# A change to a kernel

A Trainium2 kernel in raw Bass. Each change is traced through the code before it is run; then its result is given, and at the end why.

## The inputs

From the reference program:

~~~python
kernel_name = 'mk_conv_preact_d2_conv_nchw512_1294a0'
~~~

The reference program's inputs, by name, type and shape:

~~~text
x: float32 [2, 512, 64, 64]
L0_conv_ln_w: float32 [512]
L0_conv_ln_b: float32 [512]
L0_conv_in_proj_w: float32 [2048, 512]
L0_conv_conv_w: float32 [1024, 4]
L0_conv_conv_b: float32 [1024]
L0_conv_x_proj_w: float32 [64, 1024]
L0_conv_dt_proj_w: float32 [1024, 32]
L0_conv_dt_proj_b: float32 [1024]
L0_conv_A_log: float32 [1024, 16]
L0_conv_D_skip: float32 [1024]
L0_conv_out_proj_w: float32 [512, 1024]
L1_conv_m: float32 [1024, 512]
~~~

## The kernel

This version passes the check below. Parts that the changes do not touch are left out, as marked.

~~~python
from contextlib import ExitStack
import concourse.bass as bass
from concourse import mybir
F32 = mybir.dt.float32
F32R = mybir.dt.float32r
U32 = mybir.dt.uint32
ALU = mybir.AluOpType
ACT = mybir.ActivationFunctionType
AXX = mybir.AxisListType.X
P = 128
NB = 2
L = 64 * 64
T = 512
NJ = L // T
NG = NB * NJ
# ... lines 16 to 18 left out
KD = DI // P
NS = 16
# ... lines 21 to 30 left out
DELTA, DU, U, Z = range(4)
# ... lines 32 to 34 left out
    def sb(self, name, shape, dt=F32):
        return self.ctx.enter_context(self.nc.sbuf_tensor(f"{self.tag}_{name}", shape, dt))
    def ps(self, name, shape, dt=F32):
        return self.ctx.enter_context(self.nc.psum_tensor(f"{self.tag}_{name}", shape, dt))
    def sem(self, name):
        return self.ctx.enter_context(self.nc.semaphore(f"{self.tag}_{name}"))
# ... lines 41 to 44 left out
def group_params(nc, tag, keep, stats, scale, shift, early=()):
# ... lines 46 to 53 left out
        ps = w.ps("ps", [P, 2, T])
# ... lines 55 to 91 left out
def setup(nc, keep, d):
    with ExitStack() as ctx:
# ... lines 94 to 139 left out
        def _(pe):
            pe.wait_ge(norm_w, 32)
            pe.wait_ge(weights, 16)
            for m in range(2 * KD):
                for k in range(KC):
                    last = nc.tensor.matmul(bias_ps[:, m:m + 1], wf[:, k, m * P:(m + 1) * P], lnb[:, k:k + 1],
# ... lines 146 to 148 left out
        def _(dve):
# ... lines 150 to 157 left out
            with dve.Fori(0, NB * KC // 4) as i:
                for s in range(4):
                    dve.wait_ge(x_tile[s], 16 * i + 16)
                    for j in range(NJ):
                        last = nc.vector.bn_stats(keep.stats[:, 4 * i + s, j, :], xt[:, s, j * T:(j + 1) * T])
# ... lines 163 to 169 left out
def front(nc, keep, d):
    RING = 4
    ORDER = [("x", 0)] + [("d", m) for m in range(4)] + [("z", 0), ("x", 1), ("z", 1), ("x", 2), ("z", 2)]
    ORDER += [("d", m) for m in range(4, KD)] + [(what, m) for m in range(3, KD) for what in "xz"]
    AT = {what: i for i, what in enumerate(ORDER)}
# ... lines 175 to 178 left out
    with ExitStack() as ctx:
# ... lines 180 to 188 left out
        delta = w.sb("delta", [P, KD, T])
        du = w.sb("du", [P, KD, T])
# ... lines 191 to 193 left out
        half = w.sb("half", [P, 2, T])
# ... lines 195 to 320 left out
        def _(act):
# ... lines 322 to 361 left out
            def exp(g, h):
                rows = slice(4 * h, 4 * h + 4)
                act.wait_ge(s_ab, KD * g + KD + 4 * h + 4)
                nc.scalar.activation(e[:, rows, :], e[:, rows, :], ACT.Exp, scale=-1.0).then_inc(s_e, 1)
            def log(g, h):
                rows = slice(4 * h, 4 * h + 4)
# ... lines 368 to 409 left out
            act.sem_inc(s_out, KD)
            act.sem_inc(s_u, 2)
            act.sem_inc(s_z, 4)
            act.sem_inc(s_dt, 1)
            act.sem_inc(s_ab, KD)
# ... lines 415 to 425 left out
        def _(pe):
            def mean(g):
                pe.wait_ge(s_pre, 2 * g + 1)
                pe.wait_ge(s_rs, g + 1)
                nc.tensor.matmul(st_ps[:], keep.mean_w[:], half[:, 0, :], start=True, stop=True).then_inc(s_mu, 1)
            def var(g):
                pe.wait_ge(s_pre, 2 * g + 2)
                nc.tensor.matmul(st_ps[:], keep.mean_w[:], half[:, 0, :], start=True, stop=True).then_inc(s_var, 1)
            def bank_free(g, kind, m, lacks=()):
                at = AT[kind, m] - RING
# ... lines 436 to 439 left out
                past, n = ORDER[at]
# ... lines 441 to 448 left out
            def project(g, kind, m, first=False):
                col = (m if kind == "x" else KD + m) * P
                bank_free(g, kind, m, NO_DT if first else ())
                for k in range(KC):
                    if (kind, m) == ("x", 0):
                        pe.wait_ge(s_xh, KC * g + k + 1)
                        pe.wait_ge(s_xl, KC * g + k + 1)
                    last = split_matmul(nc, mm[:, AT[kind, m] % RING, :], [part[:, k, col:col + P] for part in keep.w_in],
                                        [part[:, k, :] for part in xn], k == 0, k == KC - 1)
                last.then_inc(s_mm, 5 if first and (kind, m) in (("z", 0), ("z", 2)) else 1)
# ... lines 459 to 465 left out
            def project_x(g):
                pe.wait_ge(s_dt, g + 1)
                for m in range(KD):
                    pe.wait_ge(s_u, KD * g + m + 1 + 2)
                    last = nc.tensor.matmul(xd_ps[:], keep.w_xp[:, m, :], u[:, m, :], start=(m == 0), stop=(m == KD - 1))
                last.then_inc(s_xd, 1)
            def main(b, j, after, first):
# ... lines 473 to 479 left out
                project(g, "z", 0, first)
                project(g, "x", 1, first)
                project(g, "z", 1, first)
                project(g, "x", 2, first)
                if after(1):
                    mean(g + 1)
                project(g, "z", 2, first)
                if not first:
                    project_dt(g - 1, 4, KD)
                for m in range(3, KD):
                    project(g, "x", m, first)
                    project(g, "z", m, first)
                    if m == 4 and after(1):
                        var(g + 1)
            pe.sem_inc(s_var, 1)
# ... lines 495 to 502 left out
        def _(dve):
# ... lines 504 to 509 left out
            dve.sem_inc(s_rs, 1)
            dve.sem_inc(s_rl, KD)
            dve.sem_inc(s_cv, 4)
            def over_blocks(t):
                return t[:].rearrange("p (k t) -> p k t", k=1).broadcast_to([P, KC, T])
            def add_blocks(t, n):
                nc.vector.tensor_tensor(half[:], t[:, 0:2, :], t[:, 2:4, :], ALU.add).then_inc(s_half, 1)
                dve.wait_ge(s_half, n + 1)
                nc.vector.tensor_tensor(half[:, 0, :], half[:, 0, :], half[:, 1, :], ALU.add).then_inc(s_pre, 1)
            def norm_v(b, g):
                dve.wait_ge(s_x, 16 * g + 16)
                for k in range(KC):
                    c = b * KC + k
                    nc.vector.tensor_scalar(v[:, k, :], v[:, k, :], keep.scale[:, c:c + 1], keep.shift[:, c:c + 1],
                                            ALU.mult, ALU.add).then_inc(s_v, 1)
# ... lines 525 to 537 left out
            def normalise(g):
                dve.wait_ge(s_rs, g + 2)
                nc.vector.tensor_tensor(v[:], v[:], over_blocks(rs), ALU.mult).then_inc(s_xn, 1)
            def split(g, before=None):
                dve.wait_ge(s_xn, g + 1)
                if before is not None:
                    dve.wait_ge(s_mm, count(before, "z", KD - 1))
# ... lines 545 to 550 left out
            def conv(g, m):
# ... lines 552 to 556 left out
                nc.vector.tensor_scalar(acc[:, m % 2, :], xr[:, slot, 0:T], keep.conv_w[:, m, 0:1],
                                        keep.conv_b[:, m:m + 1], ALU.mult, ALU.add).then_inc(s_cs, 1)
                for i in range(1, TAPS):
                    dve.wait_ge(s_cs, 3 * n + i)
                    last = nc.vector.scalar_tensor_tensor(acc[:, m % 2, :], xr[:, slot, i:i + T], keep.conv_w[:, m, i:i + 1],
                                                          acc[:, m % 2, :], ALU.mult, ALU.add)
                    last.then_inc(s_cs if i < TAPS - 1 else s_cv, 1)
            def positive(g, m):
# ... lines 565 to 568 left out
                nc.vector.tensor_scalar(delta[:, m, :], mm[:, AT["d", m] % RING, :], 0.0, None, ALU.max).then_inc(s_rl, 1)
            def rounded(g, h):
                dve.wait_ge(s_e, 2 * g + h + 1)
                dve.wait_ge(s_c1, KD * g + 4 * h + 4)
                nc.vector.tensor_scalar(r[:], e[:, 4 * h:4 * h + 4, :], 1.0, -1.0, ALU.add, ALU.add).then_inc(s_r, 1)
            def main(b, j, after, first):
                g = b * NJ + j
# ... lines 576 to 598 left out
                    invert(g + 1)
                conv(g, 5)
                if after(1):
                    normalise(g + 1)
                conv(g, 6)
                conv(g, 7)
                if after(1):
                    split(g + 1, g)
            norm_v(0, 0)
            add_values(0)
            centre(0)
            add_squares(0)
            invert(0)
            normalise(0)
            split(0)
            chunks(dve, main)
            for m in range(KD):
                positive(NG - 1, m)
            rounded(NG - 1, 0)
            rounded(NG - 1, 1)
def scan(nc, keep, d):
# ... lines 620 to 663 stand in the diff
        s_dut = w.sem("dut_kept")
        s_bt = w.sem("b_turned")
# ... lines 666 to 698 stand in the diff
            for b in range(NB):
                if before:
                    before(b)
                body(b, 0, 0, [(b - 1, NJ - 1), (b - 1, NJ - 2)] if b else [], True)
                body(b, 1, 1, [(b, 0), (b - 1, NJ - 1)] if b else [(b, 0)], True)
                with eng.Fori(1, NJ // 2 - (b == NB - 1)) as jj:
                    for u in range(2):
                        j = 2 * jj + u
                        body(b, j, u, [(b, j - 1), (b, j - 2)], True)
                if b == NB - 1:
                    body(b, NJ - 2, 0, [(b, NJ - 3), (b, NJ - 4)], True)
# ... lines 710 to 725 stand in the diff
                    sp.dma_start(c_rep[HALF * c:HALF * c + HALF, 2 * q:2 * q + 2],
                                 rows[c].broadcast_to([HALF, 2, T])).then_inc(s_c[q], 16)
# ... lines 728 to 738 stand in the diff
                sp.dma_start(x_res[:, m % 2, :], x_view[b, j][:, m, :]).then_inc(s_x[m % 2], 16)
            def x1_out(g, m):
                sp.wait_ge(s_res, KC * g + m + 1)
                sp.dma_start(d.x1[g][:, m, :], x_res[:, m % 2, :]).then_inc(st_x1[m % 2], 16)
            def body(b, j, u, past, more):
# ... lines 744 to 767 stand in the diff
                        x_in(*past[0], 1)
                    if i in (3, 5) and past:
                        x1_out(g - 1, (i - 3) // 2)
                        x_in(*past[0], (i + 1) // 2)
# ... lines 772 to 792 stand in the diff
            x1_out(NG - 1, 0)
            x_in(NB - 1, NJ - 1, 2)
            x1_out(NG - 1, 1)
            x_in(NB - 1, NJ - 1, 3)
            x1_out(NG - 1, 2)
            x1_out(NG - 1, 3)
            for s in st_x1:
# ... lines 800 to 1075 stand in the diff
                nc.vector.bn_stats(keep.stats[:, b * KC + m, j, :], x_res[:, m % 2, :]).then_inc(s_res, 1)
            def body(b, j, u, past, more):
                g = b * NJ + j
# ... lines 1079 to 1098 stand in the diff
            for m in range(KC):
                statistics(NB - 1, NJ - 1, m)
            dve.wait_ge(s_res, KC * NG)
def memory_setup(nc, keep, d):
    with ExitStack() as ctx:
        w = Place(nc, ctx, "ms")
        mn = w.sb("mn", [P, KK, DIM])
        sq = w.sb("sq", [P, DIM])
        norm = w.sb("norm", [P, KK])
        tr = w.ps("tr", [P, 4, T])
        s_sq = w.sem("squares")
        s_root = w.sem("root")
        step = w.sem("step")
        s_mn = w.sem("scaled")
        s_tr = w.sem("transposed")
        s_hi = w.sem("high")
        s_lo = w.sem("low")
        block = ctx.enter_context(nc.Block())
        HALVES = [(c, f) for c in range(KC) for f in range(KM // T)]
        PER = T // P
        @block.scalar
        def _(act):
# ... lines 1121 to 1127 left out
            for n, (c, f) in enumerate(HALVES):
                act.wait_ge(s_tr, n + 1)
                nc.scalar.activation(keep.mt[0][:, c, f * T:(f + 1) * T], tr[:, n % 4, :], ACT.Copy).then_inc(s_hi, 1)
        @block.tensor
        def _(pe):
            pe.sem_inc(s_lo, 4)
            pe.wait_ge(s_mn, KK)
            for n, (c, f) in enumerate(HALVES):
                pe.wait_ge(s_lo, n + 1)
                for i in range(PER):
                    last = nc.tensor.transpose(tr[:, n % 4, i * P:(i + 1) * P], mn[:, f * PER + i, c * P:(c + 1) * P],
                                               keep.ident[:])
                last.then_inc(s_tr, 1)
        @block.vector
        def _(dve):
# ... lines 1143 to 1147 left out
            for k in range(KK):
                nc.vector.tensor_scalar(mn[:, k, :], keep.m[:, k, :], norm[:, k:k + 1], None, ALU.mult).then_inc(s_mn, 1)
            for n, (c, f) in enumerate(HALVES):
                cols = slice(f * T, (f + 1) * T)
# ... lines 1152 to 1156 left out
def assign(nc, keep, d):
    SUMS = (0, 2, 4, 6, KK)
    TT = T // P
    with ExitStack() as ctx:
# ... lines 1161 to 1177 left out
        sc_ps = w.ps("sc_ps", [P, 2, KM])
        tr_ps = w.ps("tr_ps", [P, 2, T])
        sum_ps = w.ps("sum_ps", [P, 2, T])
# ... lines 1181 to 1209 left out
        def chunks(eng, main):
            def pair(b, i, fixed):
                for u in range(2):
                    g = b * NJ + 2 * i + u
                    if fixed:
                        main(g, u, g // 2, lambda n: (g + n) // NJ if g + n < NG else None, g == 0)
                    else:
                        main(g, u, b * (NJ // 2) + i, lambda n: b, False)
            for b in range(NB):
# ... lines 1219 to 1221 left out
                with eng.Fori(head, NJ // 2 - 1) as i:
                    pair(b, i, False)
                pair(b, NJ // 2 - 1, True)
        @block.sync
        def _(sp):
# ... lines 1227 to 1238 left out
            for u in range(2):
                sp.sem_inc(st_e[u], 16)
# ... lines 1241 to 1245 left out
        def _(pool):
            nc.gpsimd.memset(keep.count[:], 0.0).then_inc(s_zc, 1)
            pool.wait_ge(s_zc, 1)
            def main(g, u, i, after, first):
                for s in range(TT):
# ... lines 1251 to 1253 left out
                    nc.gpsimd.tensor_tensor(keep.count[:], keep.count[:], oh[:, u, s, :].bitcast(F32),
                                            ALU.add).then_inc(s_ct, 1)
            pool.sem_inc(s_ct, TT + 1)
# ... lines 1257 to 1259 left out
        def _(act):
            def norm_v(b, g):
                act.wait_ge(s_x, 16 * g + 16)
                for k in range(KC):
                    c = b * KC + k
                    last = nc.scalar.activation(v[:, k, :], v[:, k, :], ACT.Identity,
                                                bias=keep.shift[:, c:c + 1], scale=keep.scale[:, c:c + 1])
                last.then_inc(s_v, 1)
            def split(g):
                act.wait_ge(s_v, g + 1)
                act.wait_ge(s_sc, TT * g + 1)
                nc.scalar.activation(vp[0][:], v[:], ACT.Copy).then_inc(s_vh, 1)
            def tokens(g, u, s):
# ... lines 1273 to 1275 left out
                nc.scalar.activation(xt[0][:, u, s, :], tr_ps[:, s % 2, :], ACT.Copy).then_inc(s_xh, 1)
                act.wait_ge(s_ss, TT * g + s + 1)
                nc.scalar.activation(sq[:], tr_ps[:, s % 2, :], ACT.Square, accum_out=ss[:, s:s + 1]).then_inc(s_ss, 1)
            def exp(g, s):
# ... lines 1280 to 1282 left out
                nc.scalar.activation(e[:, s % 2, :], sc_ps[:, s % 2, :], ACT.Exp, bias=nb[:, s:s + 1],
                                     scale=rn[:, s:s + 1], accum_out=es[:, s:s + 1]).then_inc(s_ex, 1)
            def turned(g, u, i, s):
                if s == 0:
                    act.wait_ge(st_e[u], 16 * i + 16)
                for f in range(2):
                    act.wait_ge(s_tt, 2 * TT * g + 2 * s + f + 1 + 2 * TT)
                    nc.scalar.activation(et[:, u, 4 * f:4 * f + 4, s * P:(s + 1) * P],
                                         tr_ps[:, f, :].rearrange("p (k t) -> p k t", t=P), ACT.Copy).then_inc(s_et, 1)
# ... lines 1292 to 1315 left out
        def _(pe):
            def turn_tokens(g, s):
# ... lines 1318 to 1321 left out
                for k in range(KC):
                    last = nc.tensor.transpose(tr_ps[:, s % 2, k * P:(k + 1) * P], v[:, k, s * P:(s + 1) * P],
                                               keep.ident[:])
                last.then_inc(s_vt, 1)
            def turn_exp(g, s, tokens_before=None):
                pe.wait_ge(s_en, TT * g + s + 1)
                for f in range(2):
# ... lines 1329 to 1331 left out
                    for i in range(4):
                        k = 4 * f + i
                        last = nc.tensor.transpose(tr_ps[:, f, i * P:(i + 1) * P], e[:, s % 2, k * P:(k + 1) * P],
                                                   keep.ident[:])
                    last.then_inc(s_tt, 1)
            def sums(g, u, k):
# ... lines 1338 to 1340 left out
                for s in range(TT):
                    for part in xt:
                        last = nc.tensor.matmul(sum_ps[:, k % 2, :], oh[:, u, s, k * P:(k + 1) * P], part[:, u, s, :],
                                                start=(s == 0 and part is xt[0]), stop=(s == TT - 1 and part is xt[1]))
                last.then_inc(s_sp, 1)
            def main(g, u, i, after, first):
# ... lines 1347 to 1351 left out
                for s in range(TT):
# ... lines 1353 to 1355 left out
                    for f in range(KM // T):
                        cols = slice(f * T, (f + 1) * T)
                        for k in range(KC):
                            last = split_matmul(nc, sc_ps[:, s % 2, cols], [t[:, k, s * P:(s + 1) * P] for t in vp],
# ... lines 1360 to 1381 left out
        def _(dve):
# ... lines 1383 to 1425 left out
            def add(g, k):
# ... lines 1427 to 1446 left out
def readout(nc, keep, d):
    with ExitStack() as ctx:
# ... lines 1449 to 1455 left out
        o_ps = w.ps("o_ps", [P, 2, KC, T])
# ... lines 1457 to 1468 left out
        s_st = [w.sem(f"out_stored{i}") for i in range(2)]
# ... lines 1470 to 1506 left out
        def _(pe):
            pe.sem_inc(s_o, 2 * KC)
            pe.wait_ge(s_one, 1)
            for k in range(KK):
                last = nc.tensor.matmul(o_ps[:, 0, 0, k:k + 1], keep.count[:, k * P:(k + 1) * P], ones[:],
# ... lines 1512 to 1514 left out
            def body(g, u, i):
                pe.wait_ge(s_eh, g + 1)
                pe.wait_ge(s_el, g + 3)
                for m in range(KC):
                    pe.wait_ge(s_r, KC * g + m + 1)
                    for k in range(KK):
                        last = split_matmul(nc, o_ps[:, u, m, :], [t[:, k, m * P:(m + 1) * P] for t in nm],
# ... lines 1522 to 1562 left out
def program(nc, d):
    d.spill = nc.dram_tensor("spill", (NG, P, KD, 4, T), F32).ap()
    d.bc = nc.dram_tensor("bc", (NG, 2 * NS, T), F32).ap()
    d.x1 = nc.dram_tensor("x1", (NG, P, KC, T), F32).ap()
    d.soft = nc.dram_tensor("soft", (NG, P, KK, T), F32).ap()
    keep = Names()
    with ExitStack() as all_phases:
        w = Place(nc, all_phases, "keep")
        keep.ident = w.sb("ident", [P, P])
        keep.gavg = w.sb("gavg", [P, P])
        keep.gn_eps = w.sb("gn_eps", [P, 1])
        keep.stats = w.sb("stats", [P, NB * KC, NJ, 6])
        keep.scale = w.sb("scale", [P, NB * KC])
        keep.shift = w.sb("shift", [P, NB * KC])
# ... lines 1577 to 1579 left out
            keep.dskip = w.sb("dskip", [P, KD])
# ... lines 1581 to 1583 left out
                keep.b_in = w.sb("b_in", [P, 2 * KD])
# ... lines 1585 to 1621 left out
    rows = lambda t: t.reshape(-1, P, *t.shape[1:]).swapaxes(0, 1)
# ... lines 1623 to 1655 left out
~~~

## The check

Each version is built for the chip and then run in the instruction-level simulator with its race detector on. The run must end, and the outputs must be finite and agree with the reference within bounds. A version can fail by a data race, a semaphore race, a deadlock, NaN or inf, wrong values, a read of memory that it has not written, or a refusal by the build. The simulator fills memory that was never written with NaN and refuses most reads of bytes that still belong to an earlier tile.

## Change 1, to the kernel above

~~~diff
--- before.py
+++ after.py
@@ -620,44 +620,38 @@
     HALF = P // 2
     PAIRS = 8
     SCANS = 2 * PAIRS
+    ALL = KD * PAIRS
     BLOCKS = NG * KD
-    BY_PE = (0, 2)
-    BY_POOL = (1, 3)
-    FILLED = (0, 1, 4, 5)
-    IN_PLACE = (3, 7)
-    POOLED = (0, 1, 2, 4, 5, 6)
-    SLOT = (0, 1, 2, 0, 1, 2, 1, 2)
-    TURNED = 0
-    NDIAG = 4 * len(BY_PE) * 4
+    SLOT = [n % 3 for n in range(ALL - 1)] + [1]
+    PAST = [ALL - 4 - ALL, ALL - 1 - ALL, ALL - 2 - ALL] + [n - 3 for n in range(3, ALL - 1)] + [ALL - 3]
+    NDIAG = 4 * NS
+    AHEAD = 3
     with ExitStack() as ctx:
         w = Place(nc, ctx, "sc")
-        b_rep = w.sb("b_rep", [P, len(BY_POOL), 2, T])
         c_rep = w.sb("c_rep", [P, NS // 2, T])
         b_row = w.sb("b_row", [NS, T])
         b_col = w.sb("b_col", [P, 4, NS])
-        diag = w.sb("diag", [P, 2, 4 * len(BY_PE), 4, HALF])
+        diag = w.sb("diag", [P, 2, NS, 4, HALF])
         fold = w.sb("fold", [P, HALF])
-        dd = w.sb("dd", [P, 2, 2, 2, T])
-        uz = w.sb("uz", [P, 2, 2, T])
+        delta = w.sb("delta", [P, 2, 2, T])
+        duz = w.sb("duz", [P, 4, 3, T])
         dut = w.sb("dut", [P, 2, 4, P])
-        da = w.sb("da", [P, len(FILLED), 2, T])
-        dbu = w.sb("dbu", [P, len(BY_POOL), 2, 2, T])
+        da = w.sb("da", [P, 4, 2, T])
         hc = w.sb("hc", [P, PAIRS, 2, T])
         state = w.sb("state", [P, KD, SCANS])
         yg = w.sb("yg", [P, 2, KD, T])
         w_out = w.sb("w_out", [P, KD, DIM])
-        skip = w.sb("skip", [P, KD, P])
+        skip = w.sb("skip", [P, KD, HALF])
         x_res = w.sb("x_res", [P, 2, T])
-        ring = w.ps("ring", [P, 3, 2, T])
+        ring = w.ps("ring", [P, 3, 2 * T])
         y_ps = w.ps("y_ps", [P, T])
         o_ps = w.ps("o_ps", [P, T])
         s_w = w.sem("w_out_loaded")
         s_skip = w.sem("skip_made")
-        s_b = [w.sem(f"b_loaded{q}") for q in range(len(BY_POOL))]
         s_c = [w.sem(f"c_loaded{q}") for q in range(4)]
         s_row = w.sem("b_row_loaded")
-        s_dd = [w.sem(f"delta_loaded{i}") for i in range(2)]
-        s_uz = [w.sem(f"u_z_loaded{i}") for i in range(2)]
+        s_delta = [w.sem(f"delta_loaded{i}") for i in range(2)]
+        s_duz = [w.sem(f"du_u_z_loaded{i}") for i in range(4)]
         s_x = [w.sem(f"x_loaded{i}") for i in range(2)]
         s_zero = w.sem("state_zeroed")
         s_turn = w.sem("du_turned")
@@ -666,33 +660,23 @@
         s_col = w.sem("b_col_kept")
         s_diag = w.sem("diag_made")
         s_da = w.sem("da_done")
-        s_fill = w.sem("dbu_by_pe")
-        s_dbu = w.sem("dbu_by_pool")
+        s_fill = w.sem("dbu_done")
         s_h = w.sem("h_done")
         s_st = w.sem("state_kept")
-        s_hd = w.sem("weighed_by_dve")
-        s_hp = w.sem("weighed_by_pool")
+        s_hp = w.sem("weighed")
         s_acc = w.sem("hc_summed")
         s_yg = w.sem("gated")
-        s_free = w.sem("slot_found_free")
+        s_free = w.sem("waits_passed")
         s_op = w.sem("projected")
         s_sum = w.sem("x1_summed")
         s_res = w.sem("x1_done")
         st_x1 = [w.sem(f"x1_stored{i}") for i in range(2)]
         block = ctx.enter_context(nc.Block())
         x_view = d.x.rearrange("b (k p) (j r) w -> b j p k (r w)", p=P, j=NJ)
-        def h_count(g, i, p):
-            return SCANS * (KD * g + i) + 2 * p + 2
-        def st_count(g, i, p):
-            return PAIRS * (KD * g + i) + p + 1
-        def acc_count(g, i, q):
+        def pairs(g, i, p):
+            return ALL * g + PAIRS * i + p + 1
+        def summed(g, i, q):
             return 4 * (KD * g + i) + q + 1
-        def hd_count(g, i, p):
-            return len(IN_PLACE) * (KD * g + i) + IN_PLACE.index(p) + 1
-        def hp_count(g, i, p):
-            return len(POOLED) * (KD * g + i) + POOLED.index(p) + 1
-        def loaded(g, i, dmas):
-            return 16 * dmas * (KD // 2 * g + i // 2 + 1)
         def begun(value):
             return not isinstance(value, int) or value > 0
         def chunks(eng, body, before=None):
@@ -710,16 +694,12 @@
                     body(b, NJ - 1, 1, [(b, NJ - 2), (b, NJ - 3)], False)
         @block.sync
         def _(sp):
-            def dd_in(g, i):
-                src = d.spill[g][:, i, DELTA:U, :].rearrange("(h p) x t -> p h x t", h=2)
+            def delta_in(g, i):
+                src = d.spill[g][:, i, DELTA, :].rearrange("(h p) t -> p h t", h=2)
                 for c in range(2):
-                    sp.dma_start(dd[HALF * c:HALF * c + HALF, i % 2], src).then_inc(s_dd[i % 2], 16)
-            def uz_in(g, i):
-                sp.dma_start(uz[:, i % 2], d.spill[g][:, i, U:, :]).then_inc(s_uz[i % 2], 16)
-            def b_in(g, k):
-                rows = d.bc[g][4 * BY_POOL[k]:4 * BY_POOL[k] + 4, :].rearrange("(r c a) t -> c a r t", c=2, a=1)
-                for c in range(2):
-                    sp.dma_start(b_rep[HALF * c:HALF * c + HALF, k], rows[c].broadcast_to([HALF, 2, T])).then_inc(s_b[k], 16)
+                    sp.dma_start(delta[HALF * c:HALF * c + HALF, i % 2], src).then_inc(s_delta[i % 2], 16)
+            def duz_in(g, i):
+                sp.dma_start(duz[:, i % 4], d.spill[g][:, i, DU:, :]).then_inc(s_duz[i % 4], 16)
             def c_in(g, q):
                 rows = d.bc[g][NS + 4 * q:NS + 4 * q + 4, :].rearrange("(r c a) t -> c a r t", c=2, a=1)
                 for c in range(2):
@@ -728,11 +708,8 @@
             def row_in(g):
                 sp.dma_start(b_row[:], d.bc[g][0:NS, :]).then_inc(s_row, 16)
             def c_next(g, q):
-                sp.wait_ge(s_acc, acc_count(g, KD - 1, q))
+                sp.wait_ge(s_acc, summed(g, KD - 1, q))
                 c_in(g + 1, q)
-            def b_next(g, k):
-                sp.wait_ge(s_dbu, 2 * (KD * g + KD - 1) + k + 1)
-                b_in(g + 1, k)
             def x_in(b, j, m):
                 g = b * NJ + j
                 sp.wait_ge(st_x1[m % 2], 32 * g + 16 * (m // 2) + 16)
@@ -744,24 +721,24 @@
                 g = b * NJ + j
                 for i in range(KD):
                     n = KD * g + i
-                    ahead = (g, i + 1) if i + 1 < KD else (g + 1, 0)
-                    follows = i + 1 < KD or more
-                    if i == KD - 1 and more:
-                        b_next(g, 0)
-                    if follows:
+                    if i + 1 < KD:
                         if begun(n):
                             sp.wait_ge(s_h, SCANS * n)
-                        dd_in(*ahead)
+                        delta_in(g, i + 1)
                     if i == 0 and past:
-                        c_next(g - 1, 2)
                         c_next(g - 1, 3)
-                    if i == 0 and more:
-                        sp.wait_ge(s_bt, g + 1)
-                        row_in(g + 1)
-                    if follows:
-                        if begun(n):
-                            sp.wait_ge(s_yg, n)
-                        uz_in(*ahead)
+                    if i == 1 and not (isinstance(g, int) and g + 2 >= NG):
+                        sp.wait_ge(s_bt, g + 2)
+                        row_in(g + 2)
+                    if i + 2 < KD or more:
+                        ahead = (g, i + 2) if i + 2 < KD else (g + 1, i + 2 - KD)
+                        if begun(n - 1):
+                            sp.wait_ge(s_yg, n - 1)
+                        if i + 1 == KD:
+                            sp.wait_ge(s_h, SCANS * n)
+                        duz_in(*ahead)
+                        if i + 1 == KD:
+                            delta_in(g + 1, 0)
                     if i == 1 and past:
                         if len(past) > 1:
                             x1_out(g - 2, 3)
@@ -772,21 +749,22 @@
                     if i == 7:
                         if past:
                             x1_out(g - 1, 2)
+                        x_in(b, j, 0)
                         if more:
-                            b_next(g, 1)
                             c_next(g, 0)
                             c_next(g, 1)
-                        x_in(b, j, 0)
+                            c_next(g, 2)
             for s in st_x1:
                 sp.sem_inc(s, 16)
             row_in(0)
-            dd_in(0, 0)
-            uz_in(0, 0)
-            for k in range(len(BY_POOL)):
-                b_in(0, k)
+            duz_in(0, 0)
+            delta_in(0, 0)
+            duz_in(0, 1)
             for q in range(4):
                 c_in(0, q)
             sp.dma_start(w_out[:], d.w_out).then_inc(s_w, 16)
+            sp.wait_ge(s_bt, 1)
+            row_in(1)
             chunks(sp, body)
             x1_out(NG - 2, 3)
             x_in(NB - 1, NJ - 1, 1)
@@ -800,276 +778,217 @@
                 sp.wait_ge(s, 32 * NG + 16)
         @block.gpsimd
         def _(pool):
-            def decay_input(g, i, k):
-                p = 2 * BY_POOL[k] + 1
-                pool.wait_ge(s_dd[i % 2], loaded(g, i, 2))
-                if i == 0:
-                    pool.wait_ge(s_b[k], 32 * g + 32)
-                before = h_count(g, i, p) - SCANS
-                if begun(before):
-                    pool.wait_ge(s_h, before)
-                for h in range(2):
-                    du = dd[:, i % 2, h, 1:2, :].broadcast_to([P, 2, T])
-                    done = nc.gpsimd.tensor_tensor(dbu[:, k, h], b_rep[:, k], du, ALU.mult)
-                done.then_inc(s_dbu, 1)
-            def weigh(g, i, p):
-                q = p // 2
-                if i == 0:
-                    pool.wait_ge(s_c[q], 32 * g + 32)
-                pool.wait_ge(s_st, st_count(g, i, p))
-                nc.gpsimd.tensor_tensor(hc[:, p], hc[:, p], c_rep[:, 2 * q:2 * q + 2, :], ALU.mult).then_inc(s_hp, 1)
             def body(b, j, u, past, more):
                 g = b * NJ + j
                 for i in range(KD):
-                    decay_input(g, i, 1)
-                    weigh(g, i, 0)
-                    weigh(g, i, 1)
-                    if i + 1 < KD:
-                        decay_input(g, i + 1, 0)
-                    elif more:
-                        decay_input(g + 1, 0, 0)
-                    weigh(g, i, 2)
-                    weigh(g, i, 4)
-                    weigh(g, i, 5)
-                    weigh(g, i, 6)
-            decay_input(0, 0, 0)
+                    for p in range(PAIRS):
+                        q = p // 2
+                        if i == 0 and p % 2 == 0:
+                            pool.wait_ge(s_c[q], 32 * g + 32)
+                        pool.wait_ge(s_st, pairs(g, i, p))
+                        nc.gpsimd.tensor_tensor(hc[:, p], hc[:, p], c_rep[:, 2 * q:2 * q + 2, :], ALU.mult).then_inc(s_hp, 1)
             chunks(pool, body)
         @block.scalar
         def _(act):
             def keep_state(g, i, p):
-                if p in IN_PLACE:
-                    act.wait_ge(s_hd, hd_count(g, i, p))
-                    src = ring[:, SLOT[p], :, T - 1]
-                else:
-                    act.wait_ge(s_h, h_count(g, i, p))
-                    src = hc[:, p, :, T - 1]
-                nc.scalar.activation(state[:, i, 2 * p:2 * p + 2], src, ACT.Copy).then_inc(s_st, 1)
+                act.wait_ge(s_h, 2 * pairs(g, i, p))
+                nc.scalar.activation(state[:, i, 2 * p:2 * p + 2], hc[:, p, :, T - 1], ACT.Copy).then_inc(s_st, 1)
             def keep_turned(g, i):
                 act.wait_ge(s_turn, KD * g + i + 1)
-                nc.scalar.activation(dut[:, i % 2].rearrange("p k d -> p (k d)"), ring[:, TURNED, 0, :], ACT.Copy).then_inc(s_dut, 1)
+                nc.scalar.activation(dut[:, i % 2].rearrange("p k d -> p (k d)"), y_ps[:], ACT.Copy).then_inc(s_dut, 1)
             def keep_column(g):
                 act.wait_ge(s_bt, g + 1)
                 if begun(g):
                     act.wait_ge(s_diag, NDIAG * g)
-                nc.scalar.activation(b_col[:].rearrange("p k n -> p (k n)"), ring[:, TURNED, 1, 0:4 * NS], ACT.Copy).then_inc(s_col, 1)
+                nc.scalar.activation(b_col[:].rearrange("p k n -> p (k n)"), y_ps[:, 0:4 * NS], ACT.Copy).then_inc(s_col, 1)
             def make_diag(g, u, e):
-                at, k = divmod(e, 4)
-                q, n = divmod(at, 4)
-                n += 4 * BY_PE[q]
+                n, k = divmod(e, 4)
                 if e == 0:
                     act.wait_ge(s_col, g + 1)
-                nc.scalar.activation(diag[:, u, at, k, :], fold[:], ACT.Copy, scale=b_col[:, k, n:n + 1]).then_inc(s_diag, 1)
+                nc.scalar.activation(diag[:, u, n, k, :], fold[:], ACT.Copy, scale=b_col[:, k, n:n + 1]).then_inc(s_diag, 1)
             def x1_sum(g, m):
                 act.wait_ge(s_op, KC * g + m + 1)
                 nc.scalar.activation(x_res[:, m % 2, :], o_ps[:], ACT.Copy).then_inc(s_sum, 1)
-            def decay(g, i, p):
+            def decays(g, i, p):
                 if p == 0:
-                    act.wait_ge(s_dd[i % 2], loaded(g, i, 2))
-                if p == 2:
-                    before = st_count(g, i, 7) - PAIRS
-                    if begun(before):
-                        act.wait_ge(s_st, before)
-                if p == 3:
-                    act.wait_ge(s_h, h_count(g, i, 0))
-                if p == 6:
-                    act.wait_ge(s_h, h_count(g, i, 4))
-                if p == 7:
-                    act.wait_ge(s_h, h_count(g, i, 5))
+                    act.wait_ge(s_delta[i % 2], 32 * (KD // 2 * g + i // 2 + 1))
                 for r in range(2):
                     c = SCANS * i + 2 * p + r
-                    to = da[:, FILLED.index(p), r, :] if p in FILLED else ring[:, SLOT[p], r, :]
-                    nc.scalar.activation(to, dd[:, i % 2, p % 2, 0, :], ACT.Exp,
+                    nc.scalar.activation(da[:, p % 4, r, :], delta[:, i % 2, p % 2, :], ACT.Exp,
                                          scale=keep.neg_a[:, c:c + 1]).then_inc(s_da, 1)
             def body(b, j, u, past, more):
                 g = b * NJ + j
+                made = 0
                 for i in range(KD):
                     for p in range(PAIRS):
-                        if p >= 3:
-                            keep_state(g, i, p - 3)
+                        if p == 5:
+                            if i + 1 < KD:
+                                keep_turned(g, i + 1)
+                            elif more:
+                                keep_turned(g + 1, 0)
+                            if i == 0 and more:
+                                keep_column(g + 1)
+                        if p >= AHEAD:
+                            keep_state(g, i, p - AHEAD)
                         elif i:
-                            keep_state(g, i - 1, p + 5)
+                            keep_state(g, i - 1, p + PAIRS - AHEAD)
                         elif past:
-                            keep_state(g - 1, KD - 1, p + 5)
-                        decay(g, i, p)
-                        if p == 5 and i in (2, 4, 6) and past:
+                            keep_state(g - 1, KD - 1, p + PAIRS - AHEAD)
+                        decays(g, i, p)
+                        if p == 1 and i in (2, 4, 6) and past:
                             x1_sum(g - 1, i // 2 - 1)
-                        if p == 5 and i == 0 and len(past) > 1:
+                        if p == 1 and i == 0 and len(past) > 1:
                             x1_sum(g - 2, KC - 1)
-                        if p == 6 and i == 0 and more:
-                            keep_column(g + 1)
-                        if p == 6 and i + 1 < KD:
-                            keep_turned(g, i + 1)
-                        elif p == 6 and more:
-                            keep_turned(g + 1, 0)
-                        if i and 1 <= p <= 5 and 5 * (i - 1) + p - 1 < NDIAG and more:
-                            make_diag(g + 1, 1 - u, 5 * (i - 1) + p - 1)
+                        if i and more:
+                            for e in range(made, NDIAG if (i, p) == (KD - 1, PAIRS - 1) else made + 1 + (p == 0)):
+                                make_diag(g + 1, 1 - u, e)
+                                made = e + 1
             act.sem_inc(s_sum, 1)
+            keep_turned(0, 0)
             keep_column(0)
-            keep_turned(0, 0)
             act.wait_ge(s_skip, KD + 1)
             for e in range(NDIAG):
                 make_diag(0, 0, e)
             chunks(act, body)
-            for p in range(5, 8):
+            for p in range(PAIRS - AHEAD, PAIRS):
                 keep_state(NG - 1, KD - 1, p)
             x1_sum(NG - 2, 3)
             for m in range(KC):
                 x1_sum(NG - 1, m)
         @block.tensor
         def _(pe):
-            def turn(g, i, free=None):
-                pe.wait_ge(s_dd[i % 2], loaded(g, i, 2))
-                if free:
-                    pe.wait_ge(s_st, st_count(*free, 3))
-                pe.sem_inc(s_free, 1)
+            def turn(g, i):
+                pe.wait_ge(s_duz[i % 4], 16 * (KD // 4 * g + i // 4 + 1))
+                before = KD * g + i - 1
+                if begun(before):
+                    pe.wait_ge(s_yg, before)
                 for k in range(4):
-                    for h in range(2):
-                        src = dd[0:HALF, i % 2, h, 1, k::4]
-                        done = nc.tensor.transpose(ring[:, TURNED, 0, k * P + HALF * h:k * P + HALF * h + HALF], src,
-                                                   keep.ident[0:HALF, 0:HALF])
+                    done = nc.tensor.transpose(y_ps[:, k * P:k * P + P], duz[:, i % 4, 0, k::4], keep.ident[:])
                 done.then_inc(s_turn, 1)
             def turn_b(g):
                 pe.wait_ge(s_row, 16 * g + 16)
+                pe.wait_ge(s_dut, KD * g - KD + 2 if begun(g) else 1)
                 pe.sem_inc(s_free, 1)
                 for k in range(4):
-                    done = nc.tensor.transpose(ring[:, TURNED, 1, NS * k:NS * k + NS], b_row[:, k::4], keep.ident[0:NS, 0:NS])
+                    done = nc.tensor.transpose(y_ps[:, NS * k:NS * k + NS], b_row[:, k::4], keep.ident[0:NS, 0:NS])
                 done.then_inc(s_bt, 1)
             def fill(g, u, i, p):
                 q, h = divmod(p, 2)
+                at = PAIRS * i + p
+                free = 2 * (ALL * g + PAST[at] + 1)
+                if begun(free):
+                    pe.wait_ge(s_h, free)
                 if p == 0:
                     pe.wait_ge(s_dut, KD * g + i + 1)
-                    if i == 0:
-                        pe.wait_ge(s_diag, NDIAG * g + NDIAG)
-                    if i == 1:
-                        pe.wait_ge(s_col, g + 1)
-                if p == 1:
-                    before = h_count(g, i, 6) - SCANS
-                    if begun(before):
-                        pe.wait_ge(s_h, before)
-                if p == 4:
-                    pe.wait_ge(s_h, h_count(g, i, 1))
-                if p == 5:
-                    pe.wait_ge(s_h, h_count(g, i, 2))
+                if i == 0 and h == 0:
+                    pe.wait_ge(s_diag, NDIAG * g + 16 * q + 16)
                 pe.sem_inc(s_free, 1)
-                at = 4 * BY_PE.index(q)
                 for k in range(4):
                     for c in range(2):
                         for r in range(2):
                             rows = slice(HALF * r, HALF * r + HALF)
-                            to = ring[HALF * c:HALF * c + HALF, SLOT[p], r, :].rearrange("p (t n) -> p n t", n=2)
-                            done = nc.tensor.matmul(to[:, :, k::4],
-                                                    dut[rows, i % 2, k, HALF * h:HALF * h + HALF],
-                                                    diag[rows, u, at + c:at + 4:2, k, :], start=True, stop=True)
+                            to = ring[HALF * c:HALF * c + HALF, SLOT[at], T * r:T * r + T].rearrange("p (t n) -> p n t", n=2)
+                            done = nc.tensor.matmul(to[:, :, k::4], dut[rows, i % 2, k, HALF * h:HALF * h + HALF],
+                                                    diag[rows, u, 4 * q + c:4 * q + 4:2, k, :], start=True, stop=True)
                 done.then_inc(s_fill, 1)
             def add_up(g, i, q):
-                for p in (2 * q, 2 * q + 1):
-                    if p in IN_PLACE:
-                        pe.wait_ge(s_hd, hd_count(g, i, p))
-                    else:
-                        pe.wait_ge(s_hp, hp_count(g, i, p))
+                pe.wait_ge(s_hp, pairs(g, i, 2 * q + 1))
                 for r in range(2):
                     for h in range(2):
                         done = nc.tensor.matmul(y_ps[HALF * h:HALF * h + HALF, :], fold[:], hc[:, 2 * q + h, r, :],
                                                 start=False, stop=(q == 3 and r == 1))
                 done.then_inc(s_acc, 1)
-            def add_skip(g, i):
-                pe.wait_ge(s_uz[i % 2], loaded(g, i, 1))
-                before = KD * g + i
-                if begun(before):
-                    pe.wait_ge(s_yg, before)
-                nc.tensor.matmul(y_ps[:], skip[:, i, :], uz[:, i % 2, 0, :], start=True, stop=False)
+            def add_skip(g, i, turned, column):
+                if turned:
+                    pe.wait_ge(s_dut, KD * g + i + 2)
+                else:
+                    pe.wait_ge(s_yg, KD * g + i)
+                if column:
+                    pe.wait_ge(s_col, g + 2)
+                pe.sem_inc(s_free, 1)
+                for h in range(2):
+                    rows = slice(HALF * h, HALF * h + HALF)
+                    nc.tensor.matmul(y_ps[rows, :], skip[rows, i, :], duz[rows, i % 4, 1, :], start=True, stop=False)
             def project(g, u, m, first, last):
                 for i in range(first, last):
                     if i == 0:
                         pe.wait_ge(s_sum, KC * g + m + 1)
-                    done = nc.tensor.matmul(o_ps[:], w_out[:, i, m * P:(m + 1) * P], yg[:, u, i, :],
-                                            start=(i == 0), stop=False)
+                    nc.tensor.matmul(o_ps[:], w_out[:, i, m * P:(m + 1) * P], yg[:, u, i, :], start=(i == 0), stop=False)
                 if last == KD:
                     pe.wait_ge(s_x[m % 2], 32 * g + 16 * (m // 2) + 16)
-                    nc.tensor.matmul(o_ps[:], keep.ident[:], x_res[:, m % 2, :], start=False, stop=True).then_inc(s_op, 1)
+                    pe.sem_inc(s_free, 1)
+                    for h in range(2):
+                        rows = slice(HALF * h, HALF * h + HALF)
+                        done = nc.tensor.matmul(o_ps[rows, :], fold[rows, :], x_res[rows, m % 2, :], start=False, stop=True)
+                    done.then_inc(s_op, 1)
             def body(b, j, u, past, more):
                 g = b * NJ + j
                 for i in range(KD):
-                    if i or past:
-                        last = (g, i - 1) if i else (g - 1, KD - 1)
-                        add_up(*last, 2)
-                        add_up(*last, 3)
-                    ahead = (g, u, i + 1) if i + 1 < KD else (g + 1, 1 - u, 0)
                     follows = i + 1 < KD or more
+                    nxt = (g, u, i + 1) if i + 1 < KD else (g + 1, 1 - u, 0)
+                    half = 4 * (i % 2)
+                    fill(g, u, i, 3)
+                    if i:
+                        add_up(g, i - 1, 3)
+                    elif past:
+                        add_up(g - 1, KD - 1, 3)
                     fill(g, u, i, 4)
+                    if past:
+                        project(g - 1, 1 - u, i // 2, half, half + 2)
+                    if follows:
+                        turn(nxt[0], nxt[2])
                     fill(g, u, i, 5)
+                    if i == 0 and more:
+                        turn_b(g + 1)
+                    add_skip(g, i, follows, i == 0 and more)
+                    add_up(g, i, 0)
+                    fill(g, u, i, 6)
+                    add_up(g, i, 1)
+                    fill(g, u, i, 7)
                     if past:
-                        project(g - 1, 1 - u, i // 2, 4 * (i % 2), 4 * (i % 2) + 2)
-                    add_skip(g, i)
+                        project(g - 1, 1 - u, i // 2, half + 2, half + 4)
                     if follows:
-                        turn(ahead[0], ahead[2], (g, i))
-                        if i == 0 and more:
-                            turn_b(g + 1)
-                    add_up(g, i, 0)
+                        fill(*nxt, 0)
+                        fill(*nxt, 1)
+                    add_up(g, i, 2)
                     if follows:
-                        fill(*ahead, 0)
-                    if past:
-                        project(g - 1, 1 - u, i // 2, 4 * (i % 2) + 2, 4 * (i % 2) + 4)
-                    if follows:
-                        fill(*ahead, 1)
-                    add_up(g, i, 1)
+                        fill(*nxt, 2)
             turn(0, 0)
+            pe.wait_ge(s_skip, KD + 1)
             turn_b(0)
-            pe.wait_ge(s_skip, KD + 1)
             pe.wait_ge(s_w, 16)
             pe.wait_ge(s_col, 1)
-            fill(0, 0, 0, 0)
-            fill(0, 0, 0, 1)
+            for p in range(3):
+                fill(0, 0, 0, p)
             chunks(pe, body)
-            add_up(NG - 1, KD - 1, 2)
             add_up(NG - 1, KD - 1, 3)
             pe.wait_ge(s_yg, BLOCKS)
             for m in range(KC):
                 project(NG - 1, 1, m, 0, KD)
         @block.vector
         def _(dve):
+            nc.vector.tensor_tensor(fold[:], keep.ident[:, 0:HALF], keep.ident[:, HALF:P], ALU.add).then_inc(s_skip, 1)
+            dve.wait_ge(s_skip, 1)
             for i in range(KD):
-                nc.vector.tensor_scalar(skip[:, i, :], keep.ident[:], keep.dskip[:, i:i + 1], None,
-                                        ALU.mult).then_inc(s_skip, 1)
-            nc.vector.tensor_tensor(fold[:], keep.ident[:, 0:HALF], keep.ident[:, HALF:P], ALU.add).then_inc(s_skip, 1)
+                nc.vector.tensor_scalar(skip[:, i, :], fold[:], keep.dskip[:, i:i + 1], None, ALU.mult).then_inc(s_skip, 1)
             def before(b):
                 if b:
-                    dve.wait_ge(s_st, b * NJ * KD * PAIRS)
+                    dve.wait_ge(s_st, b * NJ * ALL)
                 nc.vector.memset(state[:], 0.0).then_inc(s_zero, 1)
                 dve.wait_ge(s_zero, b + 1)
             def recur(g, i, p, r):
-                q, h = divmod(p, 2)
-                n = KD * g + i
-                s = SLOT[p]
-                if r == 0 and p in FILLED:
-                    dve.wait_ge(s_fill, len(FILLED) * n + FILLED.index(p) + 1)
-                if r == 0 and p not in FILLED:
-                    dve.wait_ge(s_dbu, 2 * n + BY_POOL.index(q) + 1)
-                dve.wait_ge(s_da, SCANS * n + 2 * p + r + 1)
-                if r == 0 and p not in IN_PLACE:
-                    free = acc_count(g, i, q) - 4
-                    if begun(free):
-                        dve.wait_ge(s_acc, free)
-                to = ring[:, s, r, :] if p in IN_PLACE else hc[:, p, r, :]
-                if p in FILLED:
-                    decay = da[:, FILLED.index(p), r, :]
-                    added = ring[:, s].rearrange("p b t -> p (b t)")[:, r::2]
-                else:
-                    decay, added = ring[:, s, r, :], dbu[:, BY_POOL.index(q), h, r, :]
-                nc.vector.tensor_tensor_scan(to, decay, added, state[:, i, 2 * p + r:2 * p + r + 1],
-                                             ALU.mult, ALU.add).then_inc(s_h, 1)
-            def weigh(g, i, p):
-                q = p // 2
-                if i == 0:
-                    dve.wait_ge(s_c[q], 32 * g + 32)
-                free = acc_count(g, i, q) - 4
-                if begun(free):
+                at = PAIRS * i + p
+                if r == 0:
+                    dve.wait_ge(s_fill, pairs(g, i, p))
+                dve.wait_ge(s_da, 2 * pairs(g, i, p) + r - 1)
+                free = summed(g, i, p // 2) - 4
+                if p % 2 == 0 and r == 0 and begun(free):
                     dve.wait_ge(s_acc, free)
-                dve.wait_ge(s_h, h_count(g, i, p))
-                nc.vector.tensor_tensor(hc[:, p], ring[:, SLOT[p]], c_rep[:, 2 * q:2 * q + 2, :], ALU.mult).then_inc(s_hd, 1)
+                nc.vector.tensor_tensor_scan(hc[:, p, r, :], da[:, p % 4, r, :], ring[:, SLOT[at], r::2],
+                                             state[:, i, 2 * p + r:2 * p + r + 1], ALU.mult, ALU.add).then_inc(s_h, 1)
             def gate(g, u, i):
-                dve.wait_ge(s_acc, acc_count(g, i, 3))
-                nc.vector.tensor_tensor(yg[:, u, i, :], y_ps[:], uz[:, i % 2, 1, :], ALU.mult).then_inc(s_yg, 1)
+                dve.wait_ge(s_acc, summed(g, i, 3))
+                nc.vector.tensor_tensor(yg[:, u, i, :], y_ps[:], duz[:, i % 4, 2, :], ALU.mult).then_inc(s_yg, 1)
             def statistics(b, j, m):
                 g = b * NJ + j
                 dve.wait_ge(s_sum, KC * g + m + 1 + 1)
@@ -1079,20 +998,15 @@
                 for i in range(KD):
                     for p in range(PAIRS):
                         recur(g, i, p, 0)
-                        if p == 4:
-                            weigh(g, i, 3)
-                        if p == 0 and i:
-                            weigh(g, i - 1, 7)
-                        if p == 3 and i:
+                        if p == 2 and i:
                             gate(g, u, i - 1)
-                        elif p == 3 and past:
+                        elif p == 2 and past:
                             gate(g - 1, 1 - u, KD - 1)
                         recur(g, i, p, 1)
-                        if p == 6 and i in (2, 4, 6) and past:
+                        if p == 4 and i in (2, 4, 6) and past:
                             statistics(*past[0], i // 2 - 1)
-                        if p == 6 and i == 0 and len(past) > 1:
+                        if p == 4 and i == 0 and len(past) > 1:
                             statistics(*past[1], KC - 1)
-                weigh(g, KD - 1, 7)
             chunks(dve, body, before)
             gate(NG - 1, 1, KD - 1)
             statistics(NB - 1, NJ - 2, KC - 1)
~~~

### Trace

1. Hunks in order.
   - Constants: `SLOT`/`PAST` of 64 entries (KD=8, PAIRS=8, ALL=64), NDIAG=64, AHEAD=3.
   - Buffers: `b_rep`, `dbu`, `dd`, `uz` go. `delta` and `duz` (4 slots of du, u, z) arrive, `diag` doubles, `skip` halves. The PSUM ring is 3×2 banks, plus `y_ps` and `o_ps`.
   - Semaphores: `s_delta[2]`, `s_duz[4]`; `s_b`, `s_dbu`, `s_hd` go.
   - Sync: `delta_in`, `duz_in`, `row_in` one chunk earlier, `c_next(g, 2)` moved.
   - Pool: weighs all pairs.
   - Scalar: decays into `da[p % 4]`, turned data read from `y_ps`.
   - Tensor: transposes into `y_ps`, fills for every pair, 64-row tiles in `add_skip` and `project`.
   - Vector: one `recur` form; `fold` made before `skip`.

2. Space. SBUF bytes per partition: b_rep −8192, diag +16384, dd to delta −8192, uz to duz +16384, dbu −16384, skip −2048. The sum is −2048. PSUM: 6+1+1 = 8 banks. It fits.

3. Ring slots. n = 0..62 use n%3 and 63 uses slot 1. At 0 the slot-0 predecessor is 60 (PAST −4); at 1, slot 1 was last used by 63 (−1); at 2, slot 2 by 62 (−2); at 63, slot 1 by 61. The wait `free = 2 * (ALL * g + PAST[at] + 1)` counts both scans of that pair. For g=0, at=3 it is 2, which is pair 0 finished. For g=0, at=0 it is −6 and skipped. The table is exact.

4. Fill layout. `dut[t', k, d]` holds du[d, 4t'+k]. A 64-row tile r against `diag` selects t'=64r+j, and the output lands at T·r + 2(4j+k) + n = 2t+n. `recur` reads `r::2`, so n is its r. The B row is 4q+c+2n, and `c_rep` uses the same "(r c a)" split. Each output lies in bank r; row tile and bank go together. Each element is written once with start=True, so no sum is lost. Values agree.

5. Is `da[p % 4]` overwritten early, since `decays` waits only on delta? Before `decays(p)` the scalar engine runs `keep_state(p-3)`, waiting `s_h >= 2 * pairs`, so pair p−4 is consumed. At i=1, p=0 it waits for pair 5 of i=0, while slot 0 was pair 4's. At p=3 of the first block slots are new. Closed. `s_da` in `recur` is 2·pairs−1, then 2·pairs, matching two increments per pair.

6. Delta and duz. `s_delta` gets 32 per block of its parity; the wait is 32·(4g+i//2+1). Refill waits `s_h >= 16*n`, so block n−1's scans and hence its decays are over. Slot `(i+2)%4` of `duz` was last block n−2's. `s_yg >= n-1` counts gates 0..n−2, and that gate follows turn and skip of the same block. Blocks 2 and 3 are first use. The count 16·(2g+i//4+1) is right. At i=6 and 7 the loads go to (g+1, 0) and (g+1, 1). The vector gate reads z without its own wait, but `s_acc` comes from the tensor engine after its `s_duz` wait.

7. `y_ps` now has three uses. In block i, `add_up(i-1, 3)` runs, then `turn` waits `s_yg >= 8g+i` (gate i−1 read it). The scalar copy gives `s_dut`. `turn_b(g+1)` waits for 8g+2, precisely `keep_turned(g, 1)`. `add_skip` waits `s_dut` 8g+i+2 and, at i=0, `s_col` g+2. In the last block no turn occurs and it waits `s_yg`. No reader and writer overlap in the bank.

8. Two row tiles share a bank in `add_skip` and in the last part of `project`. The Trainium skill says different row tiles must not write one bank at once, but its measured collision is in one bank × quadrant. Here h=0 writes partitions 0–63 and h=1 writes 64–127, so quadrants are disjoint. `first_mm` clears only the quadrants written, as the skill's PSUM page states, so h=1 does not erase h=0's bits; `add_up` then accumulates on both. In `project` the preceding full-row matmuls already occupy all row groups and matmuls complete in program order. Values: `fold[rows]` is a 64×64 identity, and skip is its scaled form. This stays a small risk: the simulator's exact rule for row tiles is not shown.

9. Diagonals. Blocks 1..7 make 9 each, and the final trip extends `range(made, 64)` from 62, so 62 and 63 are made. Order is n-major, so `NDIAG * g + 16 * q + 16` covers n < 4q+4. Overwriting diag[1-u] from i=1 follows scans of chunk g, which follow all fills of g−1. `b_col` is rewritten only after the scalar engine's 64(g+1) diagonals.

10. B rows. `row_in(1)` waits `s_bt` 1; `row_in(g+2)` at i=1 waits g+2, reached by `turn_b(g+1)` at i=0. The runtime loop for b=1 reaches g=13, loading row 15; g=14 and 15 are integers and skip. In bounds.

11. Does a block deadlock? Follow block i:
   - fill 3 needs scan 0; add_up(i−1, 3) needs pair 7's state, kept at scalar p=2.
   - gate follows recur(2, 0), whose fill was issued last block; then turn, then the scalar copy at p=5.
   - fill 5 needs pair 2, whose decay was made at p=2. turn_b follows, then the column copy.
   - fill 6 needs pair 3, and add_up 1 needs state 3 at p=6. The next fills need pairs 5 and 6 (60 and 63 at a chunk end), and those scans need no later `add_up`.
   - add_up(i, 2) needs state 5, kept first in the scalar's next block.

   Sync's `c_next(g, 2)` at i=7 waits on that, after delta(g+1, 0) has been issued. `c_next(g-1, 3)` at i=0 needs add_up 3, which waits on nothing later on sync. No cycle.

12. State and hc. `recur` no longer waits `s_st`; its `s_acc` wait implies weighed pairs, hence states of the preceding block, far past chunk g−1's same block. The memset at b=1 waits 512 states. The scalar's keep at p=0..2 does not need the vector beyond finished scans, and x1_sum at p=1 needs only old projections. `hc` is reused after `add_up` of the same q.

13. Prologue and tail. Act copies `keep_turned(0, 0)` then `keep_column(0)`, matching the tensor order. `fold` precedes `skip` by `dve.wait_ge(s_skip, 1)`, and both users wait for 9. Final projections wait `s_yg` 128; x loads and stores interleave through seeded counts.

14. Forecast: every new count and reuse closes. The riskiest new access is the pair of 64-row tiles in one `y_ps` bank, closed by `y_ps[rows, :]` lying in disjoint quadrants, and the three-way reuse of `y_ps`, closed by `pe.wait_ge(s_dut, KD * g + i + 2)`. The change is expected to pass.

Verdict before the run: it passes the check (chance of passing: 84 in 100).

### Result

The version passed the check. It also gave the right result on a Trainium2 chip.

## Why change 1 passed

A near version deadlocked:

~~~text
DeadlockException: Deadlock detected!
simulate(): machine quiescent with 37 timeline(s) still parked — deadlock:
  core 0 I-15056: parked on SemWait { wait: SyncWait { sync_type: semaphore, id: 190, ant_name: Some("sc_x1_summed"), wait_mode: sem_ge_imm, wait_value: Some(2), wait_reg: None }, receive_overhead_ns: 29 }
  core 0 I-29627: parked on SemWait { wait: SyncWait { sync_type: semaphore, id: 182, ant_name: Some("sc_dbu_done"), wait_mode: sem_ge_imm, wait_value: Some(86), wait_reg: None }, receive_overhead_ns: 11 }
[cut]
~~~

From that version to this one:

~~~diff
--- before.py
+++ after.py
@@ -836,7 +836,7 @@
                             keep_state(g - 1, KD - 1, p + PAIRS - AHEAD)
                         decays(g, i, p)
-                        if p == 6 and i in (2, 4, 6) and past:
+                        if p == 1 and i in (2, 4, 6) and past:
                             x1_sum(g - 1, i // 2 - 1)
-                        if p == 6 and i == 0 and len(past) > 1:
+                        if p == 1 and i == 0 and len(past) > 1:
                             x1_sum(g - 2, KC - 1)
                         if i and more:
@@ -1004,7 +1004,7 @@
                             gate(g - 1, 1 - u, KD - 1)
                         recur(g, i, p, 1)
-                        if p == 7 and i in (2, 4, 6) and past:
+                        if p == 4 and i in (2, 4, 6) and past:
                             statistics(*past[0], i // 2 - 1)
-                        if p == 7 and i == 0 and len(past) > 1:
+                        if p == 4 and i == 0 and len(past) > 1:
                             statistics(*past[1], KC - 1)
             chunks(dve, body, before)
~~~

The most fragile order is between `project` and `x1_sum`. In chunk g=1, block i=2, the tensor engine issues fill 4, then `project(g - 1, 1 - u, i // 2, half, half + 2)`. With m=1 that waits `s_sum` for 4·0+1+1 = 2. The seed gives 1, so `x1_sum(0, 0)` must supply the other. Only after that project does the tensor queue reach `turn`, then fill 5.

Here `x1_sum` stands at scalar p == 1, before `keep_turned(g, i + 1)` at p == 5. Its `s_op` wait is met by block 1's second project, so the queue passes.

In the near version it stood at p == 6, behind `keep_turned(1, 3)`, which needs `s_turn` 12 from the unissued `turn`. Tensor waits for scalar, scalar for tensor.

The message fits. `sc_x1_summed` at 2 is likely the tensor engine's project. `sc_dbu_done` at 86 is 64+16+5+1, the vector engine at pair 5 of block 2, whose fill follows that project. Vector had not reached `statistics` at p == 7, so moving that line is not shown to matter; moving it alone is not run. The rule is the code's queue order plus the message.

The trace in hindsight. The forecast was right, but the order that decides it was not checked. Step 11 declares "No cycle" without following `project`'s wait on `s_sum`, and step 12 checks only the other half, that "x1_sum at p=1 needs only old projections", which is true.

Step 12 is false in "`recur` no longer waits `s_st`": the old `recur` waited on `s_fill` or `s_dbu`, `s_da` and `s_acc`, never on `s_st`.

The other counts recompute, −2048 bytes and `s_yg` 128 among them. Step 8's doubt about the simulator's rule for row tiles is settled by the pass for these tiles; the chip's right result covers them there.

To carry over. When a copy that frees a PSUM accumulator is moved within an engine's in-order queue, check that no wait ahead of it depends on work the consumer issues only after its own wait for that copy.
